# A change to a kernel

A Trainium2 kernel in raw Bass. Each change is traced through the code before it is run; then its result is given, and at the end why.

## The inputs

From the reference program:

~~~python
kernel_name = 'mk_sandwich_d1_jaxref_r4_bc5a52'
~~~

The reference program's inputs, by name, type and shape:

~~~text
L0_attn_x: float32 [8, 512, 512]
L0_attn_Wq: float32 [512, 512]
L0_attn_bq: float32 [512]
L0_attn_Wk: float32 [128, 512]
L0_attn_bk: float32 [128]
L0_attn_Wv: float32 [128, 512]
L0_attn_bv: float32 [128]
L0_attn_Wo: float32 [512, 512]
L0_attn_bo: float32 [512]
L0_ffn_wa: float32 [512, 16]
L0_ffn_rg: float32 [16, 512, 256]
L0_ffn_rgb: float32 [16, 256]
L0_ffn_rw1: float32 [16, 512, 256]
L0_ffn_rb1: float32 [16, 256]
L0_ffn_rw2: float32 [16, 256, 512]
L0_ffn_rb2: float32 [16, 512]
L0_ffn_sg: float32 [2, 512, 256]
L0_ffn_sgb: float32 [2, 256]
L0_ffn_sw1: float32 [2, 512, 256]
L0_ffn_sb1: float32 [2, 256]
L0_ffn_sw2: float32 [2, 256, 512]
L0_ffn_sb2: float32 [2, 512]
~~~

## The kernel

This version passes the check below. Parts that the changes do not touch are left out, as marked.

~~~python
import numpy as np
import concourse.bass as bass
from concourse import mybir
from contextlib import ExitStack
from itertools import islice
F32 = mybir.dt.float32
F32R = mybir.dt.float32r
BF16 = mybir.dt.bfloat16
I32 = mybir.dt.int32
ALU = mybir.AluOpType
ACT = mybir.ActivationFunctionType
AX = mybir.AxisListType
B, T, D = 8, 512, 512
NQ, NKV, HD, GROUP = 16, 4, 32, 4
E, F, SH = 16, 256, 2
NT = B * T // 128
NS = 2 * NT + E - 1
NSLOT = 7
XW = 516
EPS = 1e-5
SCALE = float(HD) ** -0.5
class Engine:
    def __init__(self, sem):
        self.sem, self.count, self.seen, self.todo = sem, 0, {}, []
    def __call__(self, fn, *waits, signal=True):
        self.wait(*waits)
        if not signal:
            self.todo.append(fn)
            return None
        self.count += 1
        self.todo.append(lambda e, s=self.sem: fn(e).then_inc(s, 1))
        return (self.sem, self.count)
    def wait(self, *waits):
        for sem, value in waits:
            if self.seen.get(id(sem), 0) < value:
                self.seen[id(sem)] = value
                self.todo.append(lambda e, s=sem, v=value: e.wait_ge(s, v))
    def dma(self, stream, fn, *waits):
        self.wait(*waits)
        self.todo.append(lambda e, s=stream.sem: fn(e).then_inc(s, 16))
        stream.count += 16
        return (stream.sem, stream.count)
    def run(self, e):
        for fn in self.todo:
            fn(e)
class Stream:
    def __init__(self, sem):
        self.sem, self.count = sem, 0
    def all(self):
        return (self.sem, self.count)
class Slots:
    def __init__(self, n):
        self.n, self.at, self.free, self.busy = n, -1, [[] for _ in range(n)], [False] * n
    def take(self):
        self.at += 1
        while self.busy[self.at % self.n]:
            assert not all(self.busy)
            self.at += 1
        i = self.at % self.n
        self.busy[i] = True
        return i
    def done(self, i, tokens):
        self.free[i], self.busy[i] = tokens, False
def interleave(*threads):
    live = [[g, w, 0.0] for g, w in threads]
    while live:
        for t in list(live):
            t[2] += t[1]
            while t[2] >= 1.0:
                t[2] -= 1.0
                try:
                    next(t[0])
                except StopIteration:
                    live.remove(t)
                    break
def program(nc, x, wq, bq, wk, bk, wv, bv, wo, bo, wa, w1, b1, w2, b2, rb, trig, trigk, sel, out):
    XT = nc.dram_tensor("xt_scratch", [NT, 128, 1024], F32, kind="Internal").ap()
    XN = nc.dram_tensor("xn_scratch", [NT, 128, D], F32, kind="Internal").ap()
    X1 = nc.dram_tensor("x1_scratch", [NT, 128, D], F32, kind="Internal").ap()
    XS = nc.dram_tensor("xs_scratch", [NS * 128, XW], F32, kind="Internal").ap()
    YT = nc.dram_tensor("yt_scratch", [2 * NT * 128 + NS * 128, D], F32, kind="Internal").ap()
    x_t = x.rearrange("b (i p) d -> (b i) p d", p=128)
    out_t = out.rearrange("b (i p) d -> (b i) p d", p=128)
    ctx = ExitStack()
    with ctx:
        def sem(name):
            return ctx.enter_context(nc.semaphore(name))
        pe, act, dve, pool, sp = (Engine(sem(n)) for n in ("s_pe", "s_act", "s_dve", "s_pool", "s_sp"))
        bank = [ctx.enter_context(nc.psum_tensor(f"bank{i}", [128, 512], F32)) for i in range(8)]
        oh = ctx.enter_context(nc.sbuf_tensor("oh", [128, 2, NT, E], BF16))
        pw = ctx.enter_context(nc.sbuf_tensor("pw", [128, 2, NT], F32))
        iw = ctx.enter_context(nc.sbuf_tensor("iw", [128, 4, E], F32))
        ident = ctx.enter_context(nc.sbuf_tensor("ident", [128, 128], F32))
        ones = ctx.enter_context(nc.sbuf_tensor("ones", [2, 128], F32R))
        mhalf = ctx.enter_context(nc.sbuf_tensor("mhalf", [128, 4], F32))
        def here():
            return -(-nc.sbuf_base // 32) * 32
# ... lines 98 to 101 left out
        t_iw = pool(lambda e: e.iota(iw[:, :, :], pattern=[[0, 4], [-1, E]], base=E, channel_multiplier=0,
                                     allow_small_or_imprecise_dtypes=True))
        def split(src, hi, lo, w, hi_free=()):
            th = act(lambda e: e.activation(hi, src, ACT.Copy), *w, *hi_free)
            tl = dve(lambda e: e.tensor_tensor(lo, src, hi, ALU.subtract), th)
            return th, tl
        actx = ExitStack()
        with actx:
            def sb(name, shape, dt=F32):
                return actx.enter_context(nc.sbuf_tensor(name, shape, dt))
            low = here()
            wq_s = sb("wq_s", [128, 2, 4, 512], F32R)
            wk_s = sb("wk_s", [128, 2, 4, 128], F32R)
# ... lines 115 to 121 left out
            st = sb("st", [128, 4, 512], F32R)
            mid = here()
            Qs = sb("Qs", [97, 16, 512], F32R)
            Ks = sb("Ks", [97, 2, 4, 512], F32R)
            Vs = sb("Vs", [128, 2, 4, 4, 33])
            NP = 5
            P = sb("P", [128, NP, 512])
# ... lines 129 to 134 left out
            bv_s = sb("bv_s", [2, 128], F32R)
            bst = sb("bst", [128, 4, 6])
            mv = sb("mv", [128, 4, 2])
            ve = sb("ve", [128, 4])
            rs = sb("rs", [128, 4])
            high = here()
            wo_s = sb("wo_s", [128, 2, 4, 512], F32R)
            wa_s = sb("wa_s", [128, 2, 4, E], F32R)
            bo_s = sb("bo_s", [2, 512], F32R)
            sel_s = sb("sel_s", [48, 4, 128], F32R)
            yT = sb("yT", [128, 2, 4, 512])
            den = sb("den", [16, 2, 512])
            rc = sb("rc", [48, 512], F32R)
            ynr = sb("ynr", [128, 2, 512], F32R)
            af = sb("af", [128, 4, E])
            kk = sb("kk", [128, 4, E])
            rr = sb("rr", [128, 4, 1])
            pp = sb("pp", [128, 2, 4, 1])
            zero = sb("zero", [128, XW // 4])
            bst2 = sb("bst2", [128, 6])
            mv2 = sb("mv2", [128, 2])
            ve2 = sb("ve2", [128, 1])
            rs2 = sb("rs2", [128, 1])
            xr = sb("xr", [128, 512])
            x1 = sb("x1", [128, 512])
            xn = yn = sb("xn", [128, 512])
            xt2 = ynr
            d_x = Stream(sem("d_x"))
            x_first = sp.dma(d_x, lambda e: e.dma_start(xin[:, :, :], x[0].rearrange("(i p) d -> p i d", p=128)))
            ld = [Stream(sem(f"ld{i}")) for i in range(8)]
            flat = yT[:, :, :, :].rearrange("p a b c -> p a (b c)")
            pf = P[:, :, :].rearrange("p a b -> p (a b)")
            for dst, src in ((bq_s[:, :], bq), (bk_s[:, :], bk), (cs[:, :, :], trig), (ck[:, :, :], trigk)):
                t_c = sp.dma(ld[0], lambda e, d=dst, s=src: e.dma_start(d, s))
            def load_split(n, a, dst, src):
                tl = sp.dma(ld[n], lambda e: e.dma_start(a, src))
                th = act(lambda e: e.activation(dst(0), a, ACT.Copy), tl)
                return dve(lambda e: e.tensor_tensor(dst(1), a, dst(0), ALU.subtract), th)
            load_split(1, pf[:, 0:512], lambda h: wv_s[:, h, :, :].rearrange("p a b -> p (a b)"), wv)
            load_split(2, pf[:, 512:1024], lambda h: wk_s[:, h, :, :].rearrange("p a b -> p (a b)"), wk)
            load_split(3, flat[:, 0, :], lambda h: wq_s[:, h, :, :].rearrange("p a b -> p (a b)"), wq)
            load_split(4, flat[:, 1, :], lambda h: wo_s[:, h, :, :].rearrange("p a b -> p (a b)"), wo)
            load_split(5, pf[:, 1024:1024 + 4 * E], lambda h: wa_s[:, h, :, :].rearrange("p a b -> p (a b)"), wa)
            for m, (dst, src, n) in enumerate(((bv_s, bv, 128), (bo_s, bo, 512))):
                a, q = x1[0:2, 0:n], xr[0:2, 0:n]
                row = rc[0:2, 0:n]
                w = [t3] if m else []
                tl = sp.dma(ld[6], lambda e, a=a, s=src: e.dma_start(a, s), *w)
                th = act(lambda e, a=a, r=row: e.activation(r, a, ACT.Copy), tl, *w)
                t1 = dve(lambda e, a=a, r=row, q=q: e.tensor_tensor(q, a, r, ALU.subtract), th)
                t2 = act(lambda e, d=dst, q=q: e.activation(d[0:2, :], q, ACT.Copy), t1)
                t3 = act(lambda e, d=dst, r=row: e.activation(d[0:1, :], r[0:1, :], ACT.Copy), t2)
            tl = sp.dma(ld[7], lambda e: e.dma_start(xn[0:48, :], sel))
            t_w = act(lambda e: e.activation(sel_s[:, :, :].rearrange("p a b -> p (a b)"), xn[0:48, :], ACT.Copy), tl)
            t_rc0 = dve(lambda e: e.memset(rc[:, :].bitcast(F32), 0.0), t_w, (dve.sem, dve.count))
            t_ones = dve(lambda e: e.memset(ones[:, :].bitcast(F32), 1.0))
            t_v1 = dve(lambda e: e.memset(Vs[:, :, :, :, 32:33], 1.0))
# ... lines 192 to 195 left out
            t_zero = pool(lambda e: e.memset(zero[:, :], 0.0))
            setup = [t_c, t_w, t_rc0, t_ones, t_v1, t_km, t_id, t_mh]
            m_bank = bank[2:5]
            G = Slots(2)
            M = Slots(3)
            U = Slots(2)
            Y = Slots(1)
            PS = Slots(NP)
            YR = Slots(2)
            d_q = [Stream(sem(f"d_q{i}")) for i in range(2)]
            d_k = [Stream(sem(f"d_k{i}")) for i in range(2)]
            d_m = [Stream(sem(f"d_m{i}")) for i in range(2)]
            d_y = [Stream(sem(f"d_y{i}")) for i in range(2)]
            d_xr = Stream(sem("d_xr"))
            d_st = [Stream(sem(f"d_st{i}")) for i in range(B)]
            xin_free = []
            xT_free, st_free, rp_free = [], [], []
            q_free = [[], [], [], []]
            k_free, v_free = [[], []], [[], []]
            mx_free, mT_free = [[], []], [[], []]
            yT_free, den_free = [[], []], [[], []]
            q_ok, k_ok, v_ok, m_ok, y_ok = {}, {}, {}, {}, {}
            xT_ok = {}
            def products(ps, n, lhs, rhs, waits, first=True, last_=True):
                tok = None
                for k in range(n):
                    for j, (a, b_) in enumerate(((0, 0), (0, 1), (1, 0))):
                        s, e_ = first and k == 0 and j == 0, last_ and k == n - 1 and j == 2
                        tok = pe(lambda e, l=lhs(a, k), r=rhs(b_, k), s=s, z=e_: e.matmul(ps, l, r, start=s, stop=z),
                                 *waits, signal=e_)
                        waits = ()
                return tok
            def prep(b):
                t_l = x_first if b == 0 else sp.dma(
                    d_x, lambda e: e.dma_start(xin[:, :, :], x[b].rearrange("(i p) d -> p i d", p=128)), *xin_free)
                yield
                for i in range(4):
                    t_b = dve(lambda e, i=i, bst=bst: e.bn_stats(bst[:, i, :], xin[:, i, :]), t_l)
                for i in range(4):
                    t_m = dve(lambda e, i=i, mv=mv, bst=bst: e.bn_aggr(mv[:, i, :], bst[:, i, :]), t_b)
                yield
                t_v = pool(lambda e, ve=ve, mv=mv: e.tensor_scalar(ve[:, :], mv[:, :, 1], EPS, None, ALU.add), t_m)
                t_r = pool(lambda e, rs=rs, ve=ve: e.tensor_tensor(rs[:, :], ve[:, :], mhalf[:, :], ALU.pow), t_v, t_mh)
                yield
                t_n = [dve(lambda e, i=i, mv=mv, rs=rs: e.tensor_scalar(xin[:, i, :], xin[:, i, :], mv[:, i, 0:1], rs[:, i:i + 1],
                                                          ALU.subtract, ALU.mult), t_r) for i in range(4)]
                yield
                oks = []
                for i in range(4):
                    g = G.take()
                    ps = bank[g]
                    for k in range(4):
                        t_p = pe(lambda e, i=i, k=k, ps=ps: e.transpose(ps[:, k * 128:(k + 1) * 128],
                                                                 xin[:, i, k * 128:(k + 1) * 128], ident[:, :]),
                                 t_n[i], *G.free[g], *setup, signal=k == 3)
                    v = ps[:, :].rearrange("p (k t) -> p k t", k=4)
                    th, tl = split(v, xT[:, 0, :, i * 128:(i + 1) * 128], xT[:, 1, :, i * 128:(i + 1) * 128], [t_p], xT_free)
# ... lines 253 to 280 left out
            def rope_a(pa, ra, ba, tab, n, t_p):
                o = slice(0, n)
                for j in range(2):
                    t = dve(lambda e, j=j: e.scalar_tensor_tensor(rp[o, j, :], pa[ra, :], ba, tab[ra, j, :], ALU.add, ALU.mult),
                            t_p, *rp_free)
                return t
            def rope_b(pb, rb_, bb, tab, n, t_p):
                o = slice(0, n)
                t = None
                for j in range(2):
                    w = [t] if t else []
                    t1 = dve(lambda e, j=j: e.scalar_tensor_tensor(tmp[o, :], pb[rb_, :], bb, tab[rb_, 1 - j, :],
                                                                 ALU.add, ALU.mult), t_p, *w)
                    t = dve(lambda e, j=j: e.tensor_tensor(rp[o, j, :], rp[o, j, :], tmp[o, :],
                                                           ALU.add if j else ALU.subtract), t1)
                return t1, t
# ... lines 297 to 339 left out
            def maxima(b, g):
                kb, mb = b % 2, g % 2
                later = []
                def reduce(m, parts, t_p):
                    for h, i, at in parts:
                        n = 128 * (i + 1)
                        o = 4 * (h % 4) + i
                        t_m = dve(lambda e, at=at, o=o, n=n: e.tensor_tensor_reduce(
                            out=m_bank[m][:, at:at + n], in0=m_bank[m][:, at:at + n], in1=msk[:, 512 - n:512], scale=1.0,
                            scalar=-3e38, op0=ALU.add, op1=ALU.max, accum_out=mx[:, mb, o:o + 1]),
                            t_p, t_msk, *mx_free[mb])
                    M.done(m, [t_m])
                    return t_m
# ... lines 353 to 368 left out
                q = M.take()
                t_p = pe(lambda e: e.transpose(m_bank[q][0:16, 0:128], mx[:, mb, :], ident[:, :]), t_m, *M.free[q])
                t_c = act(lambda e: e.activation(mT[:, mb, :], m_bank[q][0:16, 0:128], ACT.Copy), t_p, *mT_free[mb])
                M.done(q, [t_c])
                mx_free[mb] = [t_p]
# ... lines 374 to 378 left out
            def value(h, pieces, over, b, g):
                kb = yb = b % 2
                y = Y.take()
                ps = bank[7]
                toks = []
                for j, (kc, p, at, t_a) in enumerate(pieces):
                    n = 512 - 128 * kc
                    toks.append((p, pe(lambda e, kc=kc, p=p, at=at, n=n, j=j: e.matmul(
                        ps[0:33, kc * 128:512], Vs[:, kb, kc, g, :], P[:, p, at:at + n], start=j == 0, stop=j == 3),
                        t_a, v_ok[b], *Y.free[y])))
                for p in over:
                    PS.done(p, [toks[-1][1]])
                r = YR.take()
                t_c = act(lambda e, r=r: e.activation(yraw[:, r, :], ps[0:33, :], ACT.Copy), toks[-1][1], *YR.free[r])
                Y.done(y, [t_c])
                hh = h % 4
                sp.dma(d_y[r], lambda e, r=r, hh=hh: e.dma_start(yT[32 * hh:32 * hh + 32, yb, g, :], yraw[0:32, r, :]),
                       t_c, *yT_free[yb])
                t = sp.dma(d_y[r], lambda e, r=r, h=h: e.dma_start(den[h:h + 1, yb, :], yraw[32:33, r, :]),
                           t_c, *den_free[yb])
                YR.done(r, [t])
                if h % 4 == 3:
                    q_free[g] = [toks[-1][1]]
                    if g == 3:
                        k_free[kb], v_free[kb] = [toks[-1][1]], [toks[-1][1]]
                        y_ok[b] = [d.all() for d in d_y]
                yield
            def heads(b, g):
                kb, yb = b % 2, b % 2
                def unit(parts, diag):
                    m, p = U.take(), PS.take()
                    for h, kc, at in parts:
                        n = 512 - 128 * kc
                        t_p = pe(lambda e, m=m, h=h, kc=kc, at=at, n=n: e.matmul(
                            bank[5 + m][:, at:at + n], Ks[0:97, kb, g, kc * 128:(kc + 1) * 128],
                            Qs[0:97, h, kc * 128:512], start=True, stop=True),
                            q_ok[b, g // 2], k_ok[b], m_ok[b, g], *U.free[m])
                    t_e = act(lambda e, m=m, p=p: e.activation(P[:, p, :], bank[5 + m][:, :], ACT.Exp, scale=SCALE),
                              t_p, *PS.free[p])
                    U.done(m, [t_e])
                    if len(diag) == 1:
                        v, pat = P[:, p, 0:128], [[1, 128]]
                    else:
                        st_ = diag[1]
                        v = bass_strided(P, p, st_)
                        pat = [[0, 2], [1, 128]]
                    t_a = pool(lambda e, v=v, pat=pat: e.affine_select(out=v, in_=v, compare_op=ALU.is_ge, fill=0.0, base=0,
                                                                     pattern=pat, channel_multiplier=-1), t_e)
                    return p, t_a
                def bass_strided(P_, p, step):
                    if step == 256:
                        return P_[:, p, :].rearrange("p (a b) -> p a b", a=2)[:, :, 0:128]
                    return P_[:, p, :].rearrange("p (a b) -> p a b", a=4)[:, 0:4:3, :]
                for p in range(2):
                    h0, h1 = 4 * g + 2 * p, 4 * g + 2 * p + 1
                    p0, t0 = unit([(h0, 0, 0)], [0])
                    yield
                    p1, t1 = unit([(h0, 1, 0), (h0, 3, 384)], [0, 384])
                    yield
                    if carry:
                        for _ in value(*carry.pop()):
                            yield
                    p2, t2 = unit([(h0, 2, 0), (h1, 2, 256)], [0, 256])
                    yield
                    p3, t3 = unit([(h1, 0, 0)], [0])
                    yield
                    for _ in value(h0, [(0, p0, 0, t0), (1, p1, 0, t1), (2, p2, 0, t2), (3, p1, 384, t1)], [p0, p1], b, g):
                        yield
                    p4, t4 = unit([(h1, 1, 0), (h1, 3, 384)], [0, 384])
                    yield
                    carry.append((h1, [(0, p3, 0, t3), (1, p4, 0, t4), (2, p2, 256, t2), (3, p4, 384, t4)], [p2, p3, p4], b, g))
            af_free = []
            def bc(a):
                return a.to_broadcast([128, 4, E])
            rc_free = []
            tail_free = {"xr": [t3], "x1": [t3], "xn": [t_w], "xt": []}
            def tail(b):
                yb = b % 2
                while b not in y_ok:
                    yield
                for j in range(4):
                    c_ = slice(128 * j, 128 * j + 128)
                    t_r = dve(lambda e, c_=c_: e.reciprocal(den[:, yb, c_], den[:, yb, c_]), *y_ok[b])
                    yield
                t_h = act(lambda e: e.activation(rc[0:16, :], den[:, yb, :], ACT.Copy), t_r, *rc_free)
                t_l = dve(lambda e: e.tensor_tensor(rc[32:48, :], den[:, yb, :], rc[0:16, :], ALU.subtract), t_h)
                den_free[yb] = [t_l]
                yield
                yield
                for i in range(4):
                    t = 4 * b + i
                    tk = slice(i * 128, (i + 1) * 128)
                    t_x = sp.dma(d_xr, lambda e, t=t: e.dma_start(xr[:, :], x_t[t]), *tail_free["xr"])
                    g = G.take()
                    for q in range(4):
                        t_p = pe(lambda e, q=q, g=g, tk=tk: e.matmul(bank[g][:, q * 128:(q + 1) * 128], sel_s[:, q, :], rc[:, tk],
                                                         start=True, stop=True), t_l, *G.free[g], signal=q == 3)
                    t_rb_ = t_p
                    t_y = dve(lambda e, g=g, tk=tk: e.tensor_tensor(yn[:, :].rearrange("p (q t) -> p q t", q=4), yT[:, yb, :, tk],
                                                        bank[g][:, :].rearrange("p (q t) -> p q t", q=4), ALU.mult), t_p, *tail_free["xn"])
                    G.done(g, [t_y])
                    th = act(lambda e: e.activation(ynr[:, 0, :], yn[:, :], ACT.Copy), t_y, *tail_free["xt"])
                    yield
                    tl = dve(lambda e: e.tensor_tensor(ynr[:, 1, :], yn[:, :], ynr[:, 0, :], ALU.subtract), th)
                    yield
                    g = G.take()
                    ps = bank[g]
                    products(ps[:, :], 4, lambda a, k: ynr[:, a, k * 128:(k + 1) * 128], lambda a, k: wo_s[:, a, k, :],
                             [tl, *G.free[g]], last_=False)
                    t_p = pe(lambda e, ps=ps: e.matmul(ps[:, :], ones[0:2, :], bo_s[0:2, :], start=False, stop=True))
                    yield
                    t_b = dve(lambda e, ps=ps: e.bn_stats(bst2[:, :], ps[:, :]), t_p)
                    t_m = dve(lambda e: e.bn_aggr(mv2[:, :], bst2[:, :]), t_b)
                    t_v = pool(lambda e: e.tensor_scalar(ve2[:, :], mv2[:, 1:2], EPS, None, ALU.add), t_m)
                    t_r = pool(lambda e: e.tensor_tensor(rs2[:, :], ve2[:, :], mhalf[:, 0:1], ALU.pow), t_v)
                    yield
                    t_z = dve(lambda e, ps=ps: e.tensor_scalar(x1[:, :], ps[:, :], mv2[:, 0:1], rs2[:, 0:1],
                                                               ALU.subtract, ALU.mult), t_r, *tail_free["x1"])
                    G.done(g, [t_z])
                    t_z = dve(lambda e: e.tensor_tensor(x1[:, :], x1[:, :], xr[:, :], ALU.add), t_z, t_x)
                    tail_free["xr"] = [t_z]
                    s1 = sp.dma(d_st[b], lambda e, t=t: e.dma_start(X1[t], x1[:, :]), t_z)
                    t_b = dve(lambda e: e.bn_stats(bst2[:, :], x1[:, :]), t_z)
                    t_m = dve(lambda e: e.bn_aggr(mv2[:, :], bst2[:, :]), t_b)
                    t_v = pool(lambda e: e.tensor_scalar(ve2[:, :], mv2[:, 1:2], EPS, None, ALU.add), t_m)
                    t_r = pool(lambda e: e.tensor_tensor(rs2[:, :], ve2[:, :], mhalf[:, 0:1], ALU.pow), t_v)
                    yield
                    t_n = dve(lambda e: e.tensor_scalar(xn[:, :], x1[:, :], mv2[:, 0:1], rs2[:, 0:1],
                                                        ALU.subtract, ALU.mult), t_r, *tail_free["xn"])
                    s2 = sp.dma(d_st[b], lambda e, t=t: e.dma_start(XN[t], xn[:, :]), t_n)
                    tail_free["x1"] = [t_n, s2]
                    yield
                    g = G.take()
                    ps = bank[g]
                    for k in range(4):
                        t_p = pe(lambda e, k=k, ps=ps: e.transpose(ps[:, k * 128:(k + 1) * 128], xn[:, k * 128:(k + 1) * 128],
                                                            ident[:, :]), t_n, *G.free[g], signal=k == 3)
                    th, tl = split(ps[:, :], xt2[:, 0, :], xt2[:, 1, :], [t_p], tail_free["xt"])
                    G.done(g, [th, tl])
                    s3 = sp.dma(d_st[b], lambda e, t=t: e.dma_start(XT[t], xt2[:, :, :].bitcast(F32).rearrange("p a b -> p (a b)")), tl)
                    tail_free["xn"] = [t_p, s3]
                    yield
                    yield
                    g = G.take()
                    t_p = products(bank[g][:, 0:E], 4, lambda a, k: xt2[:, a, k * 128:(k + 1) * 128],
                                   lambda a, k: wa_s[:, a, k, :], [tl, *G.free[g]])
                    t_g = act(lambda e, g=g, i=i: e.activation(af[:, i, :], bank[g][:, 0:E], ACT.Exp, scale=-1.0),
                              t_p, *af_free)
                    G.done(g, [t_g])
                    tail_free["xt"] = [t_p, s3]
                    yield
                yT_free[yb] = [t_y]
                rc_free[:] = [t_rb_]
                yield
                bt = slice(4 * b, 4 * b + 4)
                t = dve(lambda e: e.tensor_scalar(af[:, :, :], af[:, :, :], 1.0, None, ALU.add), t_g)
                t = dve(lambda e: e.reciprocal(af[:, :, :], af[:, :, :]), t)
                for n in range(2):
                    t = dve(lambda e, n=n: e.tensor_reduce(pp[:, n, :, :], af[:, :, :], AX.X, ALU.max), t)
                    t = dve(lambda e, n=n: e.tensor_tensor(kk[:, :, :], af[:, :, :], bc(pp[:, n, :, :]), ALU.is_equal), t)
                    t = dve(lambda e: e.tensor_tensor(kk[:, :, :], kk[:, :, :], iw[:, :, :], ALU.mult), t, t_iw)
                    t = dve(lambda e: e.tensor_reduce(rr[:, :, :], kk[:, :, :], AX.X, ALU.max), t)
                    t = dve(lambda e: e.tensor_tensor(kk[:, :, :], iw[:, :, :], bc(rr[:, :, :]), ALU.is_equal), t)
                    t = dve(lambda e, n=n: e.tensor_copy(oh[:, n, bt, :], kk[:, :, :]), t)
                    if n == 0:
                        t = dve(lambda e: e.scalar_tensor_tensor(
                            af[:, :, :].rearrange("p a b -> p (a b)"), kk[:, :, :].rearrange("p a b -> p (a b)"), -4.0,
                            af[:, :, :].rearrange("p a b -> p (a b)"), ALU.mult, ALU.add), t)
                    yield
                af_free[:] = [t]
                t = dve(lambda e: e.tensor_tensor(rr[:, :, :], pp[:, 0, :, :], pp[:, 1, :, :], ALU.add), t)
                t = dve(lambda e: e.reciprocal(rr[:, :, :], rr[:, :, :]), t)
                for n in range(2):
                    t = dve(lambda e, n=n: e.tensor_tensor(pp[:, n, :, :], pp[:, n, :, :], rr[:, :, :], ALU.mult), t)
                    t = dve(lambda e, n=n: e.tensor_copy(pw[:, n, bt], pp[:, n, :, 0]), t)
                af_free[:] = [t]
                n0, n1 = NS * b // B, NS * (b + 1) // B
                for n in range(n0, n1):
                    sp.dma(d_st[b], lambda e, n=n: e.dma_start(
                        XS[128 * n:128 * n + 128, :].rearrange("p (a c) -> p a c", a=4),
                        zero[:, :].rearrange("p (o c) -> p o c", o=1).to_broadcast([128, 4, XW // 4])), t_zero)
                yield
            def chain(*gens):
                for g in gens:
                    yield from g
            def schedule(b, g):
                side = []
# ... lines 566 to 577 left out
                return side
            wst = nc.alloc_sbuf_tensor_at("wst", [128, 3072], F32, offset=low)
            ws = nc.alloc_sbuf_tensor_at("ws", [128, SH, 2, 3072], F32R, offset=low + 12288)
            assert low + 12288 + SH * 24576 <= mid
            d_w = Stream(sem("d_w"))
            w_free, w_ok = [], []
            def early():
                w_free[:] = [xT_free[0], rp_free[0], st_free[0], xin_free[0], d_x.all()]
                for x_ in range(SH):
                    t0 = sp.dma(d_w, lambda e, x_=x_: e.dma_start(wst[:, 0:2048], w1[x_]), *w_free)
                    t0 = sp.dma(d_w, lambda e, x_=x_: e.dma_start(wst[:, 2048:3072], w2[x_]))
                    yield
                    for j in range(6):
                        c_ = slice(512 * j, 512 * (j + 1))
                        th = act(lambda e, x_=x_, c_=c_: e.activation(ws[:, x_, 0, c_], wst[:, c_], ACT.Copy), t0, *(w_free if j == 0 else ()))
                        yield
                        tl = dve(lambda e, x_=x_, c_=c_: e.tensor_tensor(ws[:, x_, 1, c_], wst[:, c_], ws[:, x_, 0, c_], ALU.subtract), th)
                        yield
                    w_free[:] = [tl]
                w_ok.append(tl)
            tails = None
            interleave((chain(prep(0), proj(0, 0), maxima(0, 0)), 1))
            for b in range(B):
                if b:
                    tails = tail(b - 1)
                for g in range(4):
                    side = schedule(b, g)
                    if tails is not None:
                        n = 13
                        side.append((islice(tails, n), n))
                    if b == B - 1 and g == 1:
                        weights = early()
                    if b == B - 1 and g >= 1:
                        side.append((islice(weights, 12), 12))
                    interleave((heads(b, g), 1), *[(q, n / 14) for q, n in side])
                if tails is not None:
                    interleave((tails, 1))
            interleave((value(*carry.pop()), 1))
            interleave((tail(B - 1), 1), (weights, 1))
            attention_done = [(pe.sem, pe.count), (act.sem, act.count), (dve.sem, dve.count), (pool.sem, pool.count),
                              *[d.all() for d in d_st]] + [d.all() for d in d_y]
        fctx = ExitStack()
        with fctx:
            def sb(name, shape, dt=F32):
                return fctx.enter_context(nc.sbuf_tensor(name, shape, dt))
            assert here() == low
            taken = sb("taken", [128, 5 * 3072])
            assert here() == low + 5 * 12288
            wr = sb("wr", [128, 3, 3072])
            ring = nc.alloc_sbuf_tensor_at("ring", [128, NSLOT, 3072], F32, offset=low + 12288)
            acc = sb("acc", [128, NT, 512])
            comb = sb("comb", [128, NT, E])
            bs = sb("bs", [2, SH, 1024], F32R)
            rb_s = sb("rb_s", [48, 512], F32R)
            b2r = sb("b2r", [16, 512])
            xg = nc.alloc_sbuf_tensor_at("xg", [128, 2, 1024], F32, offset=here())
            xt = sb("xt", [128, 2, 1024], F32R)
            xs = sb("xs", [128, 2, 2, XW])
            gl = sb("gl", [128, 2, 256])
            hb = sb("hb", [128, 2, 256])
            hr = nc.alloc_sbuf_tensor_at("hr", [128, 2, 2, 256], F32, offset=here())
            hT = sb("hT", [128, 2, 2, 256], F32R)
            cT = sb("cT", [16, 2, 128])
            pos = sb("pos", [128, 2, NT], I32)
            tab = sb("tab", [1, 3, 80], I32)
# ... lines 643 to 653 left out
            GU, TR, OU = Slots(3), Slots(2), Slots(3)
            bw = wst[0:2, 0:1024]
            for x_ in range(SH):
                t0 = sp.dma(d_w, lambda e, x_=x_: e.dma_start(bw[:, 0:512], b1[x_]), *w_free)
                t0 = sp.dma(d_w, lambda e, x_=x_: e.dma_start(bw[:, 512:1024], b2[x_]))
                th = act(lambda e, x_=x_: e.activation(bs[:, x_, :], bw, ACT.Copy), t0)
                tb = dve(lambda e, x_=x_: e.tensor_tensor(wst[0:2, 1024:2048], bw, bs[:, x_, :], ALU.subtract), th)
                tb = act(lambda e, x_=x_: e.activation(bs[:, x_, :], wst[0:2, 1024:2048], ACT.Copy), tb)
                tb = act(lambda e, x_=x_: e.activation(bs[0:1, x_, :], bw[0:1, :], ACT.Copy), tb)
                w_free = [tb]
            w_ok.append(tb)
            t0 = sp.dma(d_w, lambda e: e.dma_start(wst[0:48, 0:512], rb), *w_free)
            t0 = sp.dma(d_w, lambda e: e.dma_start(b2r[:, :], b2[SH:SH + E, 0, :]), *start)
            th = act(lambda e: e.activation(rb_s[:, :], wst[0:48, 0:512], ACT.Copy), t0)
            tb = dve(lambda e: e.tensor_tensor(wst[32:48, 512:1024], wst[32:48, 0:512], rb_s[32:48, :], ALU.subtract), th)
            t_rb = act(lambda e: e.activation(rb_s[32:48, :], wst[32:48, 512:1024], ACT.Copy), tb)
            def prods(ps, n, lhs, rhs, waits, first=True):
                for k in range(n):
                    for j, (a, b_) in enumerate(((0, 0), (0, 1), (1, 0))):
                        pe(lambda e, l=lhs(a, k), r=rhs(b_, k), s=(first and k == 0 and j == 0): e.matmul(
                            ps, l, r, start=s, stop=False), *waits, signal=False)
                        waits = ()
            def pwb(n):
                return pw[:, n, :].rearrange("p (t o) -> p t o", o=1).to_broadcast([128, NT, E])
            cmb2 = wr[:, 2, 0:NT * E].rearrange("p (t e) -> p t e", e=E)
            t = dve(lambda e: e.tensor_tensor(comb[:, :, :], oh[:, 0, :, :], pwb(0), ALU.mult), *start)
            t = dve(lambda e: e.tensor_tensor(cmb2[:, :, :], oh[:, 1, :, :], pwb(1), ALU.mult), *start)
            t_comb = dve(lambda e: e.tensor_tensor(comb[:, :, :], comb[:, :, :], cmb2[:, :, :], ALU.add), t)
            t_wi = pool(lambda e: e.iota(wd[:, :, :, 1], pattern=[[NT * 128, 2], [128, NT]], base=1, channel_multiplier=1,
                                         allow_small_or_imprecise_dtypes=True), *start)
            t_own = pool(lambda e: e.iota(own[:, :], pattern=[[128, 80]], base=2 * NT * 128 + 1, channel_multiplier=1,
                                          allow_small_or_imprecise_dtypes=True), *start)
            t_wd = dve(lambda e: e.tensor_copy(wd[:, :, :, 0], pw[:, :, :]), *start)
            rt = {}
            def router():
# ... lines 689 to 697 left out
                t_io = pool(lambda e: e.iota(io[:, 0:512], pattern=[[0, E], [128, 32]], base=0, channel_multiplier=0,
                                             allow_small_or_imprecise_dtypes=True), *start)
                t_pi = pool(lambda e: e.iota(pidx[0:16, :], pattern=[[0, 1]], base=0, channel_multiplier=1,
                                             allow_small_or_imprecise_dtypes=True), t_io)
                t_pj = pool(lambda e: e.iota(pidx[32:48, :], pattern=[[0, 1]], base=0, channel_multiplier=1,
                                             allow_small_or_imprecise_dtypes=True), t_pi)
                t_m = dve(lambda e: e.tensor_tensor(mb, oh[:, 0, :, :].rearrange("p t e -> p (t e)"),
                                                    oh[:, 1, :, :].rearrange("p t e -> p (t e)"), ALU.add), *start)
                g0 = GU.take()
                t_r = pe(lambda e: e.matmul(bank[g0][:, :], upper[:, :], mb, start=True, stop=True), t_m, t_u, *start)
                g1 = GU.take()
                t_c = pe(lambda e: e.matmul(bank[g1][:, :], one_b[:, :], mb, start=True, stop=True), t_o)
# ... lines 710 to 794 left out
            def load(t):
                if t < NT:
                    s = t % 2
                    xt_ok[t] = sp.dma(d_xt[s], lambda e: e.dma_start(xt[:, s, :].bitcast(F32), XT[t]), *xt_free[s])
            def load_rows(t):
                if t < NT:
                    s = t % 2
                    for n in range(2):
                        xs_ok[t] = sp.dma(d_xs[s], lambda e, n=n: e.dma_start(xs[:, s, n, 0:512], XN[t]), *xs_free[s])
            def turn(n, t_h):
                q = n % 2
                r = TR.take()
                for k in range(2):
                    t_p = pe(lambda e, k=k: e.transpose(bank[3 + r][:, k * 128:(k + 1) * 128], hb[:, q, k * 128:(k + 1) * 128],
                                                   ident[:, :]), t_h, *TR.free[r], signal=k == 1)
                state["hb"][q] = [t_p]
                th = act(lambda e: e.activation(hT[:, q, 0, :], bank[3 + r][:, 0:256], ACT.Copy), t_p, *state["hT"][q])
                tl = dve(lambda e: e.tensor_tensor(hT[:, q, 1, :], bank[3 + r][:, 0:256], hT[:, q, 0, :], ALU.subtract), th)
                TR.done(r, [tl])
                return tl
            def shared():
# ... lines 816 to 819 left out
                N = SH * NT
# ... lines 821 to 913 left out
                def go(e):
                    ex = e.value_load(tab[0:1, 0, j:j + 1], min_val=0, max_val=E - 1)
                    sl = e.value_load(tab[0:1, 1, j:j + 1], min_val=0, max_val=NSLOT - 1)
                    fl = e.value_load(tab[0:1, 2, j:j + 1], min_val=0, max_val=1)
                    go.v = (ex, sl, fl)
                    return e.dma_start(ring[:, bass.ds(sl, 1), 0:2048], w1[bass.ds(ex + SH, 1)], cond=fl)
                def go2(e):
                    ex, sl, fl = go.v
                    go.v = None
                    return e.dma_start(ring[:, bass.ds(sl, 1), 2048:3072], w2[bass.ds(ex + SH, 1)], cond=fl)
# ... lines 924 to 926 left out
            def fetch_x(j):
                if j >= NS:
                    return
                s = j % 4
                xr_ok[j] = sp.dma(d_xr2[s], lambda e: e.dma_start(xr3[:, s, :], XS[128 * j:128 * j + 128, :]),
                                  *xr_free[s], *moved)
# ... lines 933 to 961 left out
                    def getreg(e, n=n):
                        reg[n] = e.value_load(tab[0:1, 1, n:n + 1], min_val=0, max_val=NSLOT - 1)
# ... lines 964 to 1018 left out
            NF = 4
# ... lines 1020 to 1025 left out
            def fetch(t):
                if t < NT:
                    s = t % NF
                    in_ok[t] = [sp.dma(d_z[2][s], lambda e: e.dma_start(zx[:, s, 2, :], X1[t]), *z_free[s])]
                    for k in range(2):
                        in_ok[t].append(sp.dma(d_z[k][s], lambda e, k=k: e.dma_start(zx[:, s, k, :], YT_t[k, t]), *stored))
# ... lines 1032 to 1059 left out
        def _(e):
            sp.run(e)
        @block.scalar
        def _(e):
            act.run(e)
        @block.vector
        def _(e):
            dve.run(e)
        @block.gpsimd
        def _(e):
            pool.run(e)
        @block.tensor
        def _(e):
            pe.run(e)
def kernel(**inputs):
# ... lines 1075 to 1077 left out
    A = "L0_attn_"
    S = "L0_ffn_"
    def halves(w, heads):
        return w.reshape((heads, 2, 16) + w.shape[1:])
    def chunks(w):
        return np.ascontiguousarray(w.reshape(-1, 128, w.shape[-1]).transpose(1, 0, 2).reshape(128, -1))
# ... lines 1084 to 1087 left out
    th = (np.float32(10000.0) ** (np.float32(-2.0) * np.arange(16, dtype=np.float32) / np.float32(32))).astype(np.float32)
# ... lines 1089 to 1094 left out
    def two(v):
        return np.ascontiguousarray(np.broadcast_to(v[..., None, :], v.shape[:-1] + (2, v.shape[-1])))
# ... lines 1097 to 1103 left out
    ins = {
# ... lines 1105 to 1109 left out
        "trig": np.repeat(cs, 8, axis=0), "trigk": np.tile(np.repeat(cs, 4, axis=0), (2, 1, 1)), "sel": sel.reshape(48, 512),
# ... lines 1111 to 1113 left out
    for name, v in ins.items():
        v = np.ascontiguousarray(v)
        arrays["in_" + name] = v
        args.append(nc.dram_tensor("in_" + name, v.shape, mybir.dt.from_np(v.dtype), kind="ExternalInput").ap())
    args.append(nc.dram_tensor("out_0", (B, T, D), mybir.dt.float32, kind="ExternalOutput").ap())
# ... lines 1119 to 1122 left out
~~~

## The check

Each version is built for the chip and then run in the instruction-level simulator with its race detector on. The run must end, and the outputs must be finite and agree with the reference within bounds. A version can fail by a data race, a semaphore race, a deadlock, NaN or inf, wrong values, a read of memory that it has not written, or a refusal by the build. The simulator fills memory that was never written with NaN and refuses most reads of bytes that still belong to an earlier tile. The race detector takes semaphore waits and drains, with what follows from them, as order. Queue order serves between TensorE's matmuls and transposes, except in the row-tile case below; on another engine it does not order a compute instruction's write after an earlier compute instruction's read, whatever the distance. It also counts as data races, when nothing orders them, two engines on one PSUM bank and 32-partition quadrant, reads included; two matmuls from different row tiles of one tiling mode into one bank and quadrant; and two Pool instructions in which different Q7 cores both read or both write the same 16 partitions, the cores being counted from each operand's start partition. A wait on an engine's compute instruction covers its earlier compute instructions. Most reads of SBUF or PSUM bytes last written under another tensor's name are refused, padding included.

## Change 1, to the kernel above

~~~diff
--- before.py
+++ after.py
@@ -2,7 +2,7 @@
 import concourse.bass as bass
 from concourse import mybir
 from contextlib import ExitStack
-from itertools import islice
+from itertools import islice, zip_longest
 F32 = mybir.dt.float32
 F32R = mybir.dt.float32r
 BF16 = mybir.dt.bfloat16
@@ -157,8 +157,13 @@
             rs2 = sb("rs2", [128, 1])
             xr = sb("xr", [128, 512])
             x1 = sb("x1", [128, 512])
-            xn = yn = sb("xn", [128, 512])
-            xt2 = ynr
+            xn = sb("xn", [128, 512])
+            bst5, mv5, ve5, rs5 = (sb(n, [128, w]) for n, w in (("bst5", 6), ("mv5", 2), ("ve5", 1), ("rs5", 1)))
+            at = low + 5 * 12288
+            xr_b, x1_b, xn_b = (nc.alloc_sbuf_tensor_at(n, [128, 512], F32, offset=at + 2048 * k)
+                                for k, n in enumerate(("xr_b", "x1_b", "xn_b")))
+            ynr_b = nc.alloc_sbuf_tensor_at("ynr_b", [128, 2, 512], F32R, offset=at + 6144)
+            assert at + 10240 <= mid
             d_x = Stream(sem("d_x"))
             x_first = sp.dma(d_x, lambda e: e.dma_start(xin[:, :, :], x[0].rearrange("(i p) d -> p i d", p=128)))
             ld = [Stream(sem(f"ld{i}")) for i in range(8)]
@@ -451,7 +456,11 @@
             def bc(a):
                 return a.to_broadcast([128, 4, E])
             rc_free = []
-            tail_free = {"xr": [t3], "x1": [t3], "xn": [t_w], "xt": []}
+            R0 = {"slots": G, "banks": bank[0:2], "xr": xr, "x1": x1, "xn": xn, "ynr": ynr, "bst": bst2, "mv": mv2,
+                  "ve": ve2, "rs": rs2, "d_xr": d_xr, "d_st": None, "free": {"xr": [t3], "x1": [t3], "xn": [t_w], "xt": []}}
+            R1 = {"slots": M, "banks": m_bank, "xr": xr_b, "x1": x1_b, "xn": xn_b, "ynr": ynr_b, "bst": bst5, "mv": mv5,
+                  "ve": ve5, "rs": rs5, "d_xr": Stream(sem("d_xr_b")), "d_st": Stream(sem("d_st_b")), "free": {}}
+            rc_ok, t_gs = {}, []
             def tail(b):
                 yb = b % 2
                 while b not in y_ok:
@@ -463,26 +472,42 @@
                 t_h = act(lambda e: e.activation(rc[0:16, :], den[:, yb, :], ACT.Copy), t_r, *rc_free)
                 t_l = dve(lambda e: e.tensor_tensor(rc[32:48, :], den[:, yb, :], rc[0:16, :], ALU.subtract), t_h)
                 den_free[yb] = [t_l]
-                yield
-                yield
-                for i in range(4):
+                rc_ok[b] = t_l
+                yield
+                yield
+                if b < B - 1:
+                    yield from tiles(b, range(4), R0)
+                else:
+                    for _ in tandem(tiles(b, (0, 2), R0), tiles(b, (1, 3), R1)):
+                        yield
+                yield from choose(b)
+            def tandem(*gens):
+                for _ in zip_longest(*gens):
+                    yield
+            def tiles(b, which, R):
+                yb = b % 2
+                G, banks, free = R["slots"], R["banks"], R["free"]
+                xr, x1, xn, ynr, bst2, mv2, ve2, rs2 = (R[k] for k in ("xr", "x1", "xn", "ynr", "bst", "mv", "ve", "rs"))
+                st_ = R["d_st"] or d_st[b]
+                yn, xt2 = xn, ynr
+                for i in which:
                     t = 4 * b + i
                     tk = slice(i * 128, (i + 1) * 128)
-                    t_x = sp.dma(d_xr, lambda e, t=t: e.dma_start(xr[:, :], x_t[t]), *tail_free["xr"])
+                    t_x = sp.dma(R["d_xr"], lambda e, t=t: e.dma_start(xr[:, :], x_t[t]), *free["xr"])
                     g = G.take()
                     for q in range(4):
-                        t_p = pe(lambda e, q=q, g=g, tk=tk: e.matmul(bank[g][:, q * 128:(q + 1) * 128], sel_s[:, q, :], rc[:, tk],
-                                                         start=True, stop=True), t_l, *G.free[g], signal=q == 3)
+                        t_p = pe(lambda e, q=q, g=g, tk=tk: e.matmul(banks[g][:, q * 128:(q + 1) * 128], sel_s[:, q, :], rc[:, tk],
+                                                         start=True, stop=True), rc_ok[b], *G.free[g], signal=q == 3)
                     t_rb_ = t_p
                     t_y = dve(lambda e, g=g, tk=tk: e.tensor_tensor(yn[:, :].rearrange("p (q t) -> p q t", q=4), yT[:, yb, :, tk],
-                                                        bank[g][:, :].rearrange("p (q t) -> p q t", q=4), ALU.mult), t_p, *tail_free["xn"])
+                                                        banks[g][:, :].rearrange("p (q t) -> p q t", q=4), ALU.mult), t_p, *free["xn"])
                     G.done(g, [t_y])
-                    th = act(lambda e: e.activation(ynr[:, 0, :], yn[:, :], ACT.Copy), t_y, *tail_free["xt"])
+                    th = act(lambda e: e.activation(ynr[:, 0, :], yn[:, :], ACT.Copy), t_y, *free["xt"])
                     yield
                     tl = dve(lambda e: e.tensor_tensor(ynr[:, 1, :], yn[:, :], ynr[:, 0, :], ALU.subtract), th)
                     yield
                     g = G.take()
-                    ps = bank[g]
+                    ps = banks[g]
                     products(ps[:, :], 4, lambda a, k: ynr[:, a, k * 128:(k + 1) * 128], lambda a, k: wo_s[:, a, k, :],
                              [tl, *G.free[g]], last_=False)
                     t_p = pe(lambda e, ps=ps: e.matmul(ps[:, :], ones[0:2, :], bo_s[0:2, :], start=False, stop=True))
@@ -493,45 +518,47 @@
                     t_r = pool(lambda e: e.tensor_tensor(rs2[:, :], ve2[:, :], mhalf[:, 0:1], ALU.pow), t_v)
                     yield
                     t_z = dve(lambda e, ps=ps: e.tensor_scalar(x1[:, :], ps[:, :], mv2[:, 0:1], rs2[:, 0:1],
-                                                               ALU.subtract, ALU.mult), t_r, *tail_free["x1"])
+                                                               ALU.subtract, ALU.mult), t_r, *free["x1"])
                     G.done(g, [t_z])
                     t_z = dve(lambda e: e.tensor_tensor(x1[:, :], x1[:, :], xr[:, :], ALU.add), t_z, t_x)
-                    tail_free["xr"] = [t_z]
-                    s1 = sp.dma(d_st[b], lambda e, t=t: e.dma_start(X1[t], x1[:, :]), t_z)
+                    free["xr"] = [t_z]
+                    s1 = sp.dma(st_, lambda e, t=t: e.dma_start(X1[t], x1[:, :]), t_z)
                     t_b = dve(lambda e: e.bn_stats(bst2[:, :], x1[:, :]), t_z)
                     t_m = dve(lambda e: e.bn_aggr(mv2[:, :], bst2[:, :]), t_b)
                     t_v = pool(lambda e: e.tensor_scalar(ve2[:, :], mv2[:, 1:2], EPS, None, ALU.add), t_m)
                     t_r = pool(lambda e: e.tensor_tensor(rs2[:, :], ve2[:, :], mhalf[:, 0:1], ALU.pow), t_v)
                     yield
                     t_n = dve(lambda e: e.tensor_scalar(xn[:, :], x1[:, :], mv2[:, 0:1], rs2[:, 0:1],
-                                                        ALU.subtract, ALU.mult), t_r, *tail_free["xn"])
-                    s2 = sp.dma(d_st[b], lambda e, t=t: e.dma_start(XN[t], xn[:, :]), t_n)
-                    tail_free["x1"] = [t_n, s2]
+                                                        ALU.subtract, ALU.mult), t_r, *free["xn"])
+                    s2 = sp.dma(st_, lambda e, t=t: e.dma_start(XN[t], xn[:, :]), t_n)
+                    free["x1"] = [t_n, s2]
                     yield
                     g = G.take()
-                    ps = bank[g]
+                    ps = banks[g]
                     for k in range(4):
                         t_p = pe(lambda e, k=k, ps=ps: e.transpose(ps[:, k * 128:(k + 1) * 128], xn[:, k * 128:(k + 1) * 128],
                                                             ident[:, :]), t_n, *G.free[g], signal=k == 3)
-                    th, tl = split(ps[:, :], xt2[:, 0, :], xt2[:, 1, :], [t_p], tail_free["xt"])
+                    th, tl = split(ps[:, :], xt2[:, 0, :], xt2[:, 1, :], [t_p], free["xt"])
                     G.done(g, [th, tl])
-                    s3 = sp.dma(d_st[b], lambda e, t=t: e.dma_start(XT[t], xt2[:, :, :].bitcast(F32).rearrange("p a b -> p (a b)")), tl)
-                    tail_free["xn"] = [t_p, s3]
+                    s3 = sp.dma(st_, lambda e, t=t: e.dma_start(XT[t], xt2[:, :, :].bitcast(F32).rearrange("p a b -> p (a b)")), tl)
+                    free["xn"] = [t_p, s3]
                     yield
                     yield
                     g = G.take()
-                    t_p = products(bank[g][:, 0:E], 4, lambda a, k: xt2[:, a, k * 128:(k + 1) * 128],
+                    t_p = products(banks[g][:, 0:E], 4, lambda a, k: xt2[:, a, k * 128:(k + 1) * 128],
                                    lambda a, k: wa_s[:, a, k, :], [tl, *G.free[g]])
-                    t_g = act(lambda e, g=g, i=i: e.activation(af[:, i, :], bank[g][:, 0:E], ACT.Exp, scale=-1.0),
+                    t_g = act(lambda e, g=g, i=i: e.activation(af[:, i, :], banks[g][:, 0:E], ACT.Exp, scale=-1.0),
                               t_p, *af_free)
                     G.done(g, [t_g])
-                    tail_free["xt"] = [t_p, s3]
-                    yield
-                yT_free[yb] = [t_y]
-                rc_free[:] = [t_rb_]
-                yield
+                    free["xt"] = [t_p, s3]
+                    yield
+                    t_gs[:] = [t_g]
+                    yT_free[yb] = [t_y]
+                    rc_free[:] = [t_rb_]
+                yield
+            def choose(b):
                 bt = slice(4 * b, 4 * b + 4)
-                t = dve(lambda e: e.tensor_scalar(af[:, :, :], af[:, :, :], 1.0, None, ALU.add), t_g)
+                t = dve(lambda e: e.tensor_scalar(af[:, :, :], af[:, :, :], 1.0, None, ALU.add), *t_gs)
                 t = dve(lambda e: e.reciprocal(af[:, :, :], af[:, :, :]), t)
                 for n in range(2):
                     t = dve(lambda e, n=n: e.tensor_reduce(pp[:, n, :, :], af[:, :, :], AX.X, ALU.max), t)
@@ -613,9 +640,11 @@
                 if tails is not None:
                     interleave((tails, 1))
             interleave((value(*carry.pop()), 1))
+            for k in ("xr", "x1", "xn", "xt"):
+                R1["free"][k] = [xT_free[0], rp_free[0], st_free[0], xin_free[0], d_x.all()]
             interleave((tail(B - 1), 1), (weights, 1))
             attention_done = [(pe.sem, pe.count), (act.sem, act.count), (dve.sem, dve.count), (pool.sem, pool.count),
-                              *[d.all() for d in d_st]] + [d.all() for d in d_y]
+                              *[d.all() for d in d_st], R1["d_st"].all()] + [d.all() for d in d_y]
         fctx = ExitStack()
         with fctx:
             def sb(name, shape, dt=F32):
~~~

### Trace

1. The hunks, in order.
 - The import gains `zip_longest`.
 - The aliases `yn` and `xt2` go. `bst5, mv5, ve5, rs5` are added on the stack. `xr_b, x1_b, xn_b, ynr_b` are placed at `low + 61440`.
 - `tail_free` becomes `R0["free"]`. R0 uses slots G and banks 0-1. R1 uses slots M, banks 2-4, and new semaphores `d_xr_b` and `d_st_b`.
 - `tail` is split into a prologue, `tiles` and `choose`. Batch 7 runs tiles (0, 2) on R0 in tandem with (1, 3) on R1.
 - The tile body is renamed to per-set buffers, and `t_gs`, `yT_free`, `rc_free` are set in the loop.
 - `R1["free"]` is filled before the last tail, and `attention_done` gains `R1["d_st"].all()`.

2. Placement. `ws` has `SH * 24576` = 49152 bytes from `low + 12288`, so it ends at `low + 61440`, which is exactly `at`. The four new tensors take 2048*3 + 4096 = 10240 bytes and end at `low + 71680`. The guard is `assert at + 10240 <= mid`. Printed sizes below `mid` are `wq_s` 16384, `wk_s` 4096 and `st` 8192. The used shapes give `wv_s` 4096, `xin` 8192, `xT` 16384, `rp` 4096, `tmp` 2048 and the tables `cs` and `ck` 4096 each (their declarations are partly left out). That sums to 71680, so the assert holds with equality if those seven are what lines 115 to 121 declare. Seven tensors fit seven omitted lines.

3. Stack growth. The small four pad to 32 bytes each, 128 bytes in all. The visible sum near the attention part's peak is about 201000 bytes against about 208 KiB, so this growth is far from the limit. `high` is taken before them and does not move.

4. Does R1 overwrite live bytes? The region is `st` (last 8192 bytes before `mid`) plus 2048 bytes of the tensor before it. These serve the projections and rope. The new lists are `[xT_free[0], rp_free[0], st_free[0], xin_free[0], d_x.all()]`. Whether `[0]` covers every reader sits in `finish_rope` and `proj`, which are left out. An independent path exists. The first writer of the `st` part is the DVE write of `yn`, waiting on `t_p`, a PE token. PE earlier waited on `q_ok[b, g // 2], k_ok[b]` for batch 7, which stand for the DMAs filling Qs and Ks that the heads read. Those DMAs read `st`, and they follow the rope work on DVE. For `xr_b`, the SP load comes after SP waits on the `yraw` copies (`t_c`), which follow those same PE matmuls. Both ways lead back past the last rope.

5. Does `early` collide with it? It yields 2*(1+12) = 26 times. It gets three slices of 12, so it is exhausted before the last tail; its writes stop at `low + 61440` anyway.

6. First reads of new names. `xr_b` is written by the DMA and read after `t_x`. `xn_b` is written by the `yn` multiply, then read by ACT after `t_y`. `ynr_b` plane 0 comes from ACT and plane 1 from DVE after `th`. `x1_b` is written after `t_r`, `bst5` by `bn_stats`, `mv5` by `bn_aggr`, `ve5` and `rs5` by Pool. Every one is filled over 128 partitions under its own name before a read. Pool operands stay in SBUF, and ScalarE and VectorE write 4-byte types, as the instructions did with the former buffers.

7. Reuse within R1, tile 1 then tile 3. `xr_b` is reloaded after `free["xr"] = [t_z]`. `yn` waits on `[t_p, s3]`. The `mv5` rewrite comes after PE's transposes, which waited on `t_n`; DVE then waited on later PE work. The `rs5` rewrite on Pool waits for `t_m`, a DVE count later than tile 1's readers `t_z` and `t_n`. The `ve5` rewrite waits for `t_m` too, issued after DVE waited on the earlier `t_r`. Each is ordered by a wait, not by the queue.

8. Can the DMA semaphores be met by the wrong increments? R1 has one stream: tile 1 gives s1 = 16, s2 = 32, s3 = 48. The `free["x1"]` wait is on 32 while s3 may be in flight; the Trainium skill's page "DMA: Bandwidth & Descriptors" warns that two DMAs on one semaphore can fill each other's count. Before that write, DVE waits for 48 through `free["xn"]`, so `seen` suppresses the 32 wait. When 48 is waited for, s1 of tile 3 is not issued: it needs `t_z`, after `t_y`, after the wait on 48. ACT's wait on 48 for `ynr` also precedes that `t_z`. Had R0 and R1 shared `d_st[7]`, one set's increments could have met the other's waits. R1's `"d_st": Stream(sem("d_st_b"))` rules that out, and R1 also has its own `d_xr`. R0 keeps tail order, now with two tiles.

9. PSUM. R0 touches banks 0-1, R1 banks 2-4 through `banks = m_bank`. `M.take()` needs a free slot: `maxima` finishes each with `M.done`, and all its work precedes the last tail. `M.free[g]` carries the last DVE or ACT reader of the bank, so PE's first write waits for it. Within R1, each take is followed by a done before the next: `[t_y]`, `[t_z]`, `[th, tl]`, `[t_g]`. The Trainium skill's PSUM page asks for guarding by bank and quadrant; the two sets share no bank. All PE operands start at partition 0, so no row tile changes.

10. Do the deferred lambdas see the right buffers? `xr, x1, xn, ynr, ...` are locals of each `tiles` generator and constant in it, so late binding yields that set's buffers. `g`, `ps`, `t`, `i` and `tk` are bound as defaults where they are used later. `G` is a local shadow. `R1["free"]` is filled before `tail(B - 1)` is even created.

11. Is `t_gs` late enough for `choose`? In tandem both generators have equal yields, with R0 stepping first. Tile 3's Exp is therefore emitted on ACT after tile 2's, and its assignment `t_gs[:] = [t_g]` comes last. A wait on that ACT count covers tiles 0 to 2. For b < 7 the last is tile 3. All four `af` rows are then written before DVE adds 1.

12. Early setting of `yT_free[yb]` and `rc_free`. Tail b runs beside heads of b+1, which write `yT` half `(b+1) % 2`. The carried value of batch b is emitted before `y_ok[b]` exists, thus before tail b proceeds. Heads of b+2 begin after `interleave((tails, 1))`, when the lists hold tile 3's tokens. `rc_free` is read only by the next tail. In batch 7 nobody uses either afterwards. The yield count for b < 7 is unchanged: the loop's yields, one after it, then the choice.

13. Deadlock. Every token names an instruction appended earlier, and each queue follows append order, so the tandem makes no cycle.

14. After attention, `wr` lies over the R1 buffers. `attention_done` holds all compute counts and `R1["d_st"].all()`, so the scratch stores are included; `d_xr_b` loads were waited for by DVE. The definition of `start` is left out, but the cast of waits named `*start` guards `cmb2`.

15. Weighing: no race, stale read or shared count follows from the printed lines. The riskiest new access is R1's overwrite of the `st` region, closed by the PE waits on `q_ok` and `k_ok` ahead of `t_p`, beside the listed free tokens. What remains open is the exact fit below `mid` and the hidden definition of `start`. The forecast is a pass.

Verdict before the run: it passes the check (chance of passing: 87 in 100).

### Result

The version passed the check.

## Why change 1 passed

A near version failed with a semaphore race:

~~~text
SemaphoreRace: DVE (I-11507) waits for semaphore $130 d_st7 >= 80, which can be met by SP (I-1006) (incremented it to 16), SP (I-1008) (incremented it to 32), SP (I-1010) (incremented it to 48), SP (I-1012) (incremented it to 64), SP (I-1014) (incremented it to 80) and also by SP (I-1008) (incremented it to 32), SP (I-1010) (incremented it to 48), SP (I-1012) (incremented it to 64), SP (I-1014) (incremented it to 80), SP (I-1016) (incremented it to 96): on hardware the wait may pass after either.
~~~

From that version to this one:

~~~diff
--- before.py
+++ after.py
@@ -458,7 +458,7 @@
             rc_free = []
             R0 = {"slots": G, "banks": bank[0:2], "xr": xr, "x1": x1, "xn": xn, "ynr": ynr, "bst": bst2, "mv": mv2,
-                  "ve": ve2, "rs": rs2, "d_xr": d_xr, "free": {"xr": [t3], "x1": [t3], "xn": [t_w], "xt": []}}
+                  "ve": ve2, "rs": rs2, "d_xr": d_xr, "d_st": None, "free": {"xr": [t3], "x1": [t3], "xn": [t_w], "xt": []}}
             R1 = {"slots": M, "banks": m_bank, "xr": xr_b, "x1": x1_b, "xn": xn_b, "ynr": ynr_b, "bst": bst5, "mv": mv5,
-                  "ve": ve5, "rs": rs5, "d_xr": Stream(sem("d_xr_b")), "free": {}}
+                  "ve": ve5, "rs": rs5, "d_xr": Stream(sem("d_xr_b")), "d_st": Stream(sem("d_st_b")), "free": {}}
             rc_ok, t_gs = {}, []
             def tail(b):
@@ -489,4 +489,5 @@
                 G, banks, free = R["slots"], R["banks"], R["free"]
                 xr, x1, xn, ynr, bst2, mv2, ve2, rs2 = (R[k] for k in ("xr", "x1", "xn", "ynr", "bst", "mv", "ve", "rs"))
+                st_ = R["d_st"] or d_st[b]
                 yn, xt2 = xn, ynr
                 for i in which:
@@ -522,5 +523,5 @@
                     t_z = dve(lambda e: e.tensor_tensor(x1[:, :], x1[:, :], xr[:, :], ALU.add), t_z, t_x)
                     free["xr"] = [t_z]
-                    s1 = sp.dma(d_st[b], lambda e, t=t: e.dma_start(X1[t], x1[:, :]), t_z)
+                    s1 = sp.dma(st_, lambda e, t=t: e.dma_start(X1[t], x1[:, :]), t_z)
                     t_b = dve(lambda e: e.bn_stats(bst2[:, :], x1[:, :]), t_z)
                     t_m = dve(lambda e: e.bn_aggr(mv2[:, :], bst2[:, :]), t_b)
@@ -530,5 +531,5 @@
                     t_n = dve(lambda e: e.tensor_scalar(xn[:, :], x1[:, :], mv2[:, 0:1], rs2[:, 0:1],
                                                         ALU.subtract, ALU.mult), t_r, *free["xn"])
-                    s2 = sp.dma(d_st[b], lambda e, t=t: e.dma_start(XN[t], xn[:, :]), t_n)
+                    s2 = sp.dma(st_, lambda e, t=t: e.dma_start(XN[t], xn[:, :]), t_n)
                     free["x1"] = [t_n, s2]
                     yield
@@ -540,5 +541,5 @@
                     th, tl = split(ps[:, :], xt2[:, 0, :], xt2[:, 1, :], [t_p], free["xt"])
                     G.done(g, [th, tl])
-                    s3 = sp.dma(d_st[b], lambda e, t=t: e.dma_start(XT[t], xt2[:, :, :].bitcast(F32).rearrange("p a b -> p (a b)")), tl)
+                    s3 = sp.dma(st_, lambda e, t=t: e.dma_start(XT[t], xt2[:, :, :].bitcast(F32).rearrange("p a b -> p (a b)")), tl)
                     free["xn"] = [t_p, s3]
                     yield
@@ -644,5 +645,5 @@
             interleave((tail(B - 1), 1), (weights, 1))
             attention_done = [(pe.sem, pe.count), (act.sem, act.count), (dve.sem, dve.count), (pool.sem, pool.count),
-                              *[d.all() for d in d_st]] + [d.all() for d in d_y]
+                              *[d.all() for d in d_st], R1["d_st"].all()] + [d.all() for d in d_y]
         fctx = ExitStack()
         with fctx:
~~~

The two-chain tail could most easily have broken at its DMA store counts. In this version each set has its own store stream, chosen by `st_ = R["d_st"] or d_st[b]`. On either stream the first tile's X1, XN and XT stores reach 16, 32 and 48. The next `yn` multiply waits for 48 through `free["xn"]`. The set's next X1 store waits for a `t_z` behind that multiply, so nothing else can supply the count.

In the near version both sets used `d_st[b]`. By the tandem order the six stores would raise `d_st7` to 16, 32, 48, 64, 80 and 96, the fifth likely being R0's XT store and the sixth R1's. The message shows DVE waiting for 80, satisfiable by I-1006 to I-1014 or by I-1008 to I-1016, so I-1006 need not have landed. The DVE wait is likely R0's second `yn` multiply. The missing store could equally be the XN store that still reads `xn`; that case was not run.

The deciding rule comes from the message and the DMA page: with several unordered DMAs in flight on one semaphore, a threshold below their total, which different sets of them can meet, does not identify which ones landed. The page reports stale data from this on trn2. `R1["d_st"].all()` keeps the second stream within `attention_done`.

The trace in hindsight. The forecast was right. Step 8 decided it: it counted 16, 32, 48 per stream and said that on a shared `d_st[7]` "one set's increments could have met the other's waits", which the near run shows. Steps 2, 3, 4 and 14 rested partly on left-out lines: the seven declarations, the space total, what `q_ok` and the `[0]` lists cover, and `start`. The recount of step 2 gives 28672 + 43008 = 71680. The pass settles that the assert holds and that the checker found the overlay of `st` and the later reuse ordered; the chip itself was not run.

To carry over. When a serial chain of DMA stores is split into two interleaved chains, recount every intermediate wait on their semaphore and check that, unless the waiting engine already knows that the DMAs the wait counts have landed, no later DMA on it can be in flight before they have; here each chain got its own stream, also listed in the final wait.
